# A change to a kernel

A Trainium2 kernel in raw Bass. Each change is traced through the code before it is run; then its result is given, and at the end why.

## The inputs

From the reference program:

~~~python
kernel_name = 'mk_adj_preln_d4_adj_r2_f03cf6'
~~~

The reference program's inputs, by name, type and shape:

~~~text
x: float32 [4096, 128]
adj: float32 [4096, 4096]
L0_gnn_W: float32 [128, 128]
L0_gnn_b: float32 [128]
L1_gnn_W: float32 [128, 128]
L1_gnn_b: float32 [128]
L2_gnn_weight: float32 [128, 128]
L2_gnn_a_l: float32 [128]
L2_gnn_a_r: float32 [128]
L2_gnn_b: float32 [128]
L3_gnn_gat_W: float32 [3, 128, 128]
L3_gnn_gat_a: float32 [3, 256, 1]
L3_gnn_edge_Wih: float32 [384, 128]
L3_gnn_edge_Whh: float32 [384, 128]
L3_gnn_edge_bih: float32 [384]
L3_gnn_edge_bhh: float32 [384]
L3_gnn_node_Wih: float32 [384, 128]
L3_gnn_node_Whh: float32 [384, 128]
L3_gnn_node_bih: float32 [384]
L3_gnn_node_bhh: float32 [384]
~~~

## The kernel

This version passes the check below. Parts that the changes do not touch are left out, as marked.

~~~python
import itertools
from contextlib import ExitStack
import concourse.bass as bass
from concourse import mybir
from concourse.alu_op_type import AluOpType as ALU
ACT = mybir.ActivationFunctionType
AX = mybir.AxisListType
F32 = mybir.dt.float32
F32R = mybir.dt.float32r
BF16 = mybir.dt.bfloat16
I32 = mybir.dt.int32
FP8 = mybir.dt.float8e4
P = 128
N = 4096
T = N // P
W = 512
C = N // W
Q = W // P
G = T // Q
UNIT = Q * W
# ... lines 21 to 27 left out
VCOLS = 3 * HEADS * WINDOWS
ECOLS = 3 * 2 * HEADS + 1
EPAD = 32
SCORES = 2 * HEADS
# ... lines 32 to 35 left out
GROUPS = 8
AHEAD = 2
EARLY = T - 2 * Q
# ... lines 39 to 44 stand in the diff
U_STEPS = 7
EDGE_STEPS = 4
NORM_STEPS, NORM_SUMS, NORM_EXP = 18, 3, 15
# ... lines 48 to 50 left out
def at(c, step, off, size):
    if isinstance(c, int):
        return slice(step * c + off, step * c + off + size)
    return bass.ds(c * step + off, size)
class Steps:
    def __init__(self, eng, sem, k, c):
        self.eng, self.sem, self.k, self.base, self.n = eng, sem, k, c * k, 0
    def inc(self, instruction):
        self.n += 1
        instruction.then_inc(self.sem, 1)
    def link(self, instruction):
        self.inc(instruction)
# ... lines 63 to 72 stand in the diff
            return ctx.enter_context(nc.sbuf_tensor(name, shape, dt))
        def sem(name):
            return ctx.enter_context(nc.semaphore(name))
# ... lines 76 to 78 left out
        bank = [ctx.enter_context(nc.psum_tensor(f"bank{i}", [P, W], F32)) for i in range(8)]
        a_lo = shared("a_lo", [P, G * UNIT], F32R)
        ring = sb("ring", [P, G * UNIT])
        x = sb("x", [P, N])
        s_hi = shared("s_hi", [P, N], F32R)
        reg1 = sb("reg1", [P, N])
        s_lo = shared("s_lo", [P, N], F32R)
        reg2 = sb("reg2", [P, N])
        reg3 = sb("reg3", [P, N + T])
        reg4 = sb("reg4", [P, N + W])
        a_hi = shared("a_hi", [P, 8192], F32R)
        work = sb("work", [P, 8192])
        outT = sb("outT", [P, W])
        hn = sb("hn", [P, W])
        hT = sb("hT", [P, W])
        wts = sb("wts", [P, 10 * P])
        gru = sb("gru", [P, 4 * 3 * P])
        cols = sb("cols", [P, 21])
        diag = sb("diag", [P, T])
        ident = sb("ident", [P, P])
        ident_r = sb("ident_r", [P, P], F32R)
        ones = sb("ones", [P, P])
# ... lines 101 to 105 left out
        b2all = sb("b2all", [P, P])
        wel = sb("wel", [P, P])
        wlr = sb("wlr", [P, 2])
        wa = sb("wa", [P, SCORES])
        gb = sb("gb", [P, 8])
        dinv0 = sb("dinv0", [P, T])
        dinv1 = sb("dinv1", [P, T])
# ... lines 113 to 115 left out
        bnst = sb("bnst", [P, C * 6])
        bnmv = sb("bnmv", [P, 6])
        elr = sb("elr", [P, 2 * T])
# ... lines 119 to 134 left out
        w0t, w1t, w2, w2t = (wts[:, i * P:(i + 1) * P] for i in range(4))
        gat_w = [wts[:, (4 + k) * P:(5 + k) * P] for k in range(HEADS)]
        gat_wt = [wts[:, (7 + k) * P:(8 + k) * P] for k in range(HEADS)]
        def gate_w(cell, hidden, gate):
            i = (2 * cell + hidden) * 3 + gate
            return gru[:, i * P:(i + 1) * P]
        rows = reg4[0:1, 0:2 * P]
        degp = reg4[:, 512:512 + 2 * T]
        deg = reg4[:, 1024:1024 + 7 * T]
# ... lines 144 to 149 stand in the diff
            return bank[b][:, (i % 2) * 256:(i % 2) * 256 + P + 1]
        SP = 7168
        sp_all = work[:, SP:SP + T * EPAD // 2].bitcast(BF16)
        sm_all = work[:, SP + T * EPAD // 2:SP + T * EPAD].bitcast(BF16)
        ucut = work[:, 6144:6144 + 2 * Q * SCORES]
        def plus_minus(region, b):
            both = region[:, b * (UNIT // 2):(b + 1) * (UNIT // 2)]
# ... lines 157 to 185 left out
        spare = ring[:, RING_OUT * UNIT:G * UNIT]
        rden = spare[:, 0:HEADS * W]
        nk = spare[:, 3 * W:6 * W]
        n_temps = [spare[:, (6 + i) * W:(7 + i) * W] for i in range(6)]
# ... lines 190 to 196 stand in the diff
        s_degr = sem("degree_root")
        NODE = ("deg", "agg0", "agg1", "gat")
        s_ln, s_root, s_hturn, s_hT, s_proj, s_pkeep = (
            {p: sem(f"{p}_{what}") for p in NODE}
            for what in ("norm_steps", "norm_root", "h_turned", "hT_kept", "projected", "projection_kept"))
        s_pkeep_act = sem("agg1_projection_kept_act")
# ... lines 203 to 212 stand in the diff
        s_gmm = s_mm["gat"]
        s_hkept = sem("gat_h_kept")
        s_fix = {p: sem(f"{p}_diagonal_cleared") for p in ("edge", "out")}
        s_mask = sem("edge_masks")
        s_stored = [sem(f"masks_stored{b}") for b in range(MASKS)]
        s_mload = [sem(f"masks_loaded{b}") for b in range(MLOADS)]
        s_ee, s_prep, s_ptop, s_vexp = sem("edge_steps"), sem("prep_steps"), sem("prep_top"), sem("prep_exp")
        s_flag = sem("flag_ready")
        s_ne, s_nexp, s_nturn, s_nrow = sem("norm_steps"), sem("norm_exp"), sem("norm_rows_turned"), sem("norm_rows_kept")
        s_relu, s_clamp, s_exp = sem("out_first_clamped"), sem("out_clamped"), sem("out_exp")
        s_y, s_used = sem("out_weights"), sem("out_tile_used")
        s_slow = sem("out_negative_steps")
        s_line = sem("rows_stored")
        s_guards, s_dens = [sem(f"guards_loaded{i}") for i in range(2)], sem("dens_loaded")
        s_nk, s_es = sem("out_sums_kept"), sem("edge_support")
        s_src, s_gm, s_ga, s_gv, s_ct, s_res = ({p: sem(f"{p}_{what}") for p in ("edge", "out")}
                                                for what in ("cell_source", "gates_multiplied", "gates_tanh",
                                                             "gates_steps", "cell_turned", "result"))
        s_store = sem("out_stored")
        def hold(eng):
            eng.sem_inc(s_passed, 1)
        SLOTS = {"agg0": G, "agg1": G, "gat": G, "edge": RING_EDGE, "out": RING_OUT}
        arrival, landed = {}, [0] * G
        for p in SLOTS:
# ... lines 237 to 242 stand in the diff
        def ring_at(p, g, off=0, size=UNIT, c=0):
            slot = (c * G + g) % SLOTS[p]
            return slice(slot * UNIT + off, slot * UNIT + off + size)
        def unit_read(p, n):
            return (s_y, (n + 1) * Q) if p == "out" else (s_mm[p], n + 1)
        PARTS = ("edge", "out")
        def guards_loaded(c):
            return s_guards[c % 2], 16 * (c // 2 + 1)
        block = ctx.enter_context(nc.Block())
        @block.sync
# ... lines 253 to 275 stand in the diff
            def store_masks(n):
                sp.wait_ge(s_mask, n + 1)
                sp.dma_start(masks_d[n * P:(n + 1) * P, :], made[n % MASKS][2]).then_inc(s_stored[n % MASKS], 16)
            def load_masks(n):
                b = n % MLOADS
                if n >= MLOADS:
                    sp.wait_ge(s_mm["norm"], n - MLOADS + 1)
                elif b < MLOADS // 2:
                    sp.wait_ge(s_mm["edge"], C * G)
# ... lines 285 to 291 stand in the diff
                load("edge", n)
            for n in range(C * G):
# ... lines 294 to 296 left out
            for b in range(MASKS):
                sp.wait_ge(s_stored[b], 16 * (C * G // MASKS))
# ... lines 299 to 302 left out
            def spread(first_row, c, dst):
                return sp.dma_start(dst.rearrange("p (k i) -> p k i", k=HEADS),
                                    lines_d[first_row:first_row + HEADS, c * W:(c + 1) * W].unsqueeze(0)
                                    .to_broadcast([P, HEADS, W]))
            def load_guards(c):
                sp.wait_ge(s_line, 16 * (c + 1))
                if c > 1:
                    sp.wait_ge(s_clamp, (c - 1) * T)
                    sp.wait_ge(s_relu, (c - 1) * T)
                spread(0, c, guards_at(c)).then_inc(s_guards[c % 2], 16)
            def load_dens(c):
                if c:
                    sp.wait_ge(s_nk, HEADS * c)
                else:
                    sp.wait_ge(s_mm["norm"], G * C)
                spread(HEADS, c, rden).then_inc(s_dens, 16)
# ... lines 319 to 330 left out
        def _(pool):
            pool.memset(ident[:, :], 0.0).then_inc(s_pc, 1)
            pool.memset(ones[:, :], 1.0).then_inc(s_pc, 1)
            pool.wait_ge(s_pc, 2)
            pool.affine_select(out=ident[:, :], in_=ident[:, :], compare_op=ALU.not_equal, fill=1.0,
                               base=0, pattern=[[-1, P]], channel_multiplier=1).then_inc(s_pc, 1)
        @block.scalar
        def _(act):
# ... lines 339 to 374 stand in the diff
                tiles_ = slice(first, end)
# ... lines 376 to 392 stand in the diff
                    for g in range(G):
                        if c > 1 and g == 1:
                            finish_hT(p, c - 1)
                        if c > 1 and g == 4:
                            project_keep(p, c - 2)
                        if c > 0 and g == 3:
# ... lines 399 to 424 stand in the diff
                act.activation(reg2[:, at(c, W, -W, W)], bank[3][:, :], ACT.Copy).then_inc(s_hT["gat"], 1)
            def keep_h(c):
                act.wait_ge(s_ln["gat"], c * LN_STEPS["gat"])
                act.activation(reg1[:, at(c, W, -W, W)], hn[:, :], ACT.Relu).then_inc(s_hkept, 1)
            for c in range(C):
                for g in range(G):
# ... lines 431 to 451 left out
                    else:
                        act.wait_ge(s_mm["agg1"], G * C - 3 + n)
# ... lines 454 to 545 left out
            for c in range(C):
                for t in range(T):
# ... lines 548 to 564 left out
                    act.activation(tiles(n), tiles(n), ACT.Exp, scale=-1.0).then_inc(s_exp, 1)
# ... lines 566 to 571 left out
        def _(dve):
            def spread(ap, n, axis=2):
                shape = [P, ap.shape[1]]
                shape.insert(axis, n)
                return ap.unsqueeze(axis).to_broadcast(shape)
            s = Steps(dve, s_dc, 2, 0)
            dve.memset(inv32[:, :], 1.0 / 32)
            for b in range(WINDOWS):
                dve.memset(wconst[:, b:b + 1], STEP * b + LIFT)
                dve.memset(wconst[:, WINDOWS + b:WINDOWS + b + 1], float(WINDOWS - b))
            dve.wait_ge(s_pc, 3)
            dve.tensor_scalar(offdiag[:, :], ident[:, :], -1.0, 1.0, ALU.mult, ALU.add)
# ... lines 584 to 590 stand in the diff
                dve.tensor_copy(gb[:, 4 * cell + 2:4 * cell + 3], cols[:, bi + 2:bi + 3])
                last = dve.tensor_copy(gb[:, 4 * cell + 3:4 * cell + 4], cols[:, bh + 2:bh + 3])
            s.link(last)
            s.done()
            gb_v = gb[:, :].rearrange("p (c g) -> p c g", g=4)[:, :, 0:2]
# ... lines 596 to 606 stand in the diff
            def norm_in(s, c):
                for q in range(Q):
                    last = dve.bn_stats(stats[:, q * 6:(q + 1) * 6], x[:, at(c, W, q * P, P)])
                s.link(last)
                hold(dve)
                for q in range(Q):
# ... lines 613 to 665 stand in the diff
                s.done()
            def bn_norm(g):
                if g:
                    dve.wait_ge(s_bnturn, g)
# ... lines 670 to 676 stand in the diff
                    last = dve.scalar_tensor_tensor(xq, bank[2][:, q * P:(q + 1) * P], dinv[:, at(c, Q, q - Q, 1)],
                                                    xq, ALU.mult, ALU.add)
# ... lines 679 to 711 stand in the diff
                            agg_project(p, c - 1)
                        if c > 0 and g == 6:
                            dve.wait_ge(s_hturn[p], c - 1)
                            s.inc(norm_out(s, p, c - 1, c))
                            s.done()
                        dve.wait_ge(s_ahi[p], n + 1)
# ... lines 718 to 731 stand in the diff
                dve.memset(spv[:, :, ECOLS - 1:EPAD], 0.0)
                dve.memset(smv[:, :, ECOLS - 1:ECOLS], 1.0)
                dve.memset(smv[:, :, ECOLS:EPAD], 0.0)
            def gat_nodes_in(c, s):
                e = el02[:, at(c, Q, -Q, Q)]
                dve.wait_ge(s_mm["gat"], c * G)
# ... lines 738 to 745 left out
                for q in range(Q):
                    xq = x[:, at(c, W, q * P - W, P)]
# ... lines 748 to 753 left out
            def gat_nodes_out(c, s):
                if c == 1:
                    dve.wait_ge(s_hturn["agg1"], C)
# ... lines 757 to 761 left out
                s = Steps(dve, s_pkeep["gat"], U_STEPS, c - 1)
# ... lines 763 to 797 left out
                s = Steps(dve, s_ln["gat"], LN_STEPS["gat"], c - 1)
# ... lines 799 to 801 left out
                        sa = Steps(dve, s_ln["agg1"], LN_STEPS["agg1"], C - 1)
# ... lines 803 to 828 left out
            def masks(n):
# ... lines 830 to 838 left out
                src = ring[:, ring_at("edge", g, c=c)]
# ... lines 840 to 869 left out
            def result(p, c):
# ... lines 871 to 873 left out
                for q in range(Q):
                    xq = x[:, at(c, W, q * P - W, P)]
                    dst = xq if p == "edge" else res[:, q * P:(q + 1) * P]
# ... lines 877 to 881 left out
            s = Steps(dve, s_ln["gat"], LN_STEPS["gat"], C - 1)
# ... lines 883 to 890 left out
                    s = Steps(dve, s_gv["edge"], CELL_STEPS, c - 1)
# ... lines 892 to 932 left out
            KW = HEADS * WINDOWS
            s.link(dve.memset(top[:, 16:17], 0.0))
            for part, sign in itertools.product(range(PREP_PARTS), range(2)):
# ... lines 936 to 941 left out
                parts = [v.rearrange("p (t v) -> p t v", v=VCOLS)[:, span, i * KW:(i + 1) * KW] for i in range(3)]
# ... lines 943 to 957 left out
            s = Steps(dve, s_gv["edge"], CELL_STEPS, C - 1)
# ... lines 959 to 1041 left out
            def out_pass(negatives):
                for n in range(AHEAD):
                    clamps(n, negatives)
                for c in range(C):
                    s = Steps(dve, s_gv["out"], CELL_STEPS, c - 1)
                    for t in range(T):
# ... lines 1048 to 1057 left out
                        dve.tensor_tensor(tv, tv, spread(ring[:, ring_at("out", g, q * W, W)], HEADS, 1),
                                          ALU.mult).then_inc(s_y, 1)
# ... lines 1060 to 1082 left out
        @block.tensor
        def _(pe):
            def turn(dst, src, m=P):
# ... lines 1086 to 1104 stand in the diff
                    pe.wait_ge(s_hkept, c)
                    src = reg1[:, at(c, W, -W, W)]
# ... lines 1107 to 1124 stand in the diff
                    pe.wait_ge(s_pkeep_act, c - 1)
                    pe.matmul(bank[5][:, :], wel[:, :], hT[:, :], start=True, stop=True)
                    for q in range(Q):
                        pe.matmul(bank[6][:, 2 * q:2 * q + 2], hT[:, q * P:(q + 1) * P], wlr[:, :],
                                  start=True, stop=True)
                    for q in range(Q):
                        last = pe.matmul(bank[4][:, q * P:(q + 1) * P], hT[:, q * P:(q + 1) * P], w2,
                                         start=True, stop=True)
                else:
                    pe.wait_ge(s_pkeep_act, C)
                    pe.wait_ge(s_pkeep[p], (c - 1) * U_STEPS)
                    for q in range(Q):
# ... lines 1137 to 1151 stand in the diff
                    if c > 1:
                        pe.wait_ge(s_ne, (c - 2) * NORM_STEPS + NORM_SUMS)
                else:
                    pe.wait_ge(s_ln[p], (c - 1) * LN_STEPS[p])
                hold(pe)
                turn(bank[0 if p == "norm" and c == C else 2], outT, m).then_inc(s_turn[p], 1)
            def own_rows(acc, c):
                for q in range(Q):
                    t = c * Q + q
# ... lines 1161 to 1173 stand in the diff
                    for g in range(G):
# ... lines 1175 to 1186 stand in the diff
                        if c == 0 and g == 7 or c > 0 and g == 2:
                            own_rows(acc, c)
                        for q in range(Q):
# ... lines 1190 to 1197 left out
                        last.then_inc(s_mm[p], 1)
                        if c > 1 and g == 0:
                            project(p, c - 1)
                        if c > 0 and g == 0:
                            turn_sum(p, c)
                        if c > 0 and g == 5:
# ... lines 1204 to 1212 stand in the diff
                elif c == 1:
                    pe.wait_ge(s_pkeep_act, C)
                    pe.wait_ge(s_pkeep["agg1"], C)
                else:
                    pe.wait_ge(s_sum["agg1"], C)
                for g in range(G):
# ... lines 1219 to 1233 left out
                    if c > 1 and g == 1:
                        turn_h("gat", c - 1)
                    if c > 1 and g == 3:
# ... lines 1237 to 1242 stand in the diff
                if g == 0:
                    if c > 1:
                        pe.wait_ge(s_sum["edge"], c - 1)
                        pe.wait_ge(s_src["edge"], c - 1)
                    elif c == 1:
                        pe.wait_ge(s_hT["gat"], C)
                    else:
                        pe.wait_ge(s_ln["gat"], (C - 2) * LN_STEPS["gat"] + GAT_TAKEN)
                if c == 0:
                    pe.wait_ge(s_pkeep["gat"], (g + 1) * U_STEPS)
# ... lines 1253 to 1263 left out
                last.then_inc(s_mm["edge"], 1)
            def turn_edge(c):
                pe.wait_ge(s_sum["edge"], c)
# ... lines 1267 to 1272 left out
            def gates(p, c):
# ... lines 1274 to 1278 left out
                src, h, cell = (e_temps if p == "edge" else n_temps)[0], reg2[:, at(c, W, -W, W)], PARTS.index(p)
# ... lines 1280 to 1419 left out
~~~

## The check

Each version is built for the chip and then run in the instruction-level simulator with its race detector on. The run must end, and the outputs must be finite and agree with the reference within bounds. A version can fail by a data race, a semaphore race, a deadlock, NaN or inf, wrong values, a read of memory that it has not written, or a refusal by the build. The simulator fills memory that was never written with NaN and refuses most reads of bytes that still belong to an earlier tile.

## Change 1, to the kernel above

~~~diff
--- before.py
+++ after.py
@@ -39,6 +39,7 @@
 GBUFS = 3
 WINDOW_MIN = 2.3e-19
 ROUND = 12582912.0
+DEG_STEPS, DEG_ROOT = 5, 3
 LN_STEPS = {"deg": 5, "agg0": 6, "agg1": 6, "gat": 11}
 LN_ROOT = {"deg": 3, "agg0": 4, "agg1": 4, "gat": 9}
 GAT_TAKEN = 5
@@ -63,10 +64,6 @@
         self.eng.wait_ge(self.sem, self.base + self.n)
     def done(self):
         assert self.n == self.k, (self.sem, self.n)
-def over_chunks(eng, body):
-    body(0, True)
-    with eng.Fori(1, C) as c:
-        body(c, False)
 def build(nc, x_d, rows_d, cols_d, diag_d, w_d, gru_d, col_d, row_d, masks_d, lines_d, out_d):
     with ExitStack() as ctx:
         def sb(name, shape, dt=F32):
@@ -144,6 +141,8 @@
         def gunit(g):
             b = g % GBUFS
             return work[:, b * UNIT:(b + 1) * UNIT]
+        def layer_hn(c):
+            return (hn, outT)[c % 2]
         xw = reg3[:, :].rearrange("p (t f) -> p t f", f=P + 1)
         def gat_acc(c, i):
             b = (0, 5)[c % 2] + i // 2
@@ -190,7 +189,8 @@
         res = spare[:, 12 * W:13 * W]
         s_passed = sem("waits_passed")
         s_const, s_xin = sem("constants_loaded"), sem("x_loaded")
-        s_rows = [sem(f"row_tile_loaded{i}") for i in range(4)]
+        s_rows = [sem(f"row_half_loaded{i}") for i in range(G)]
+        s_gru = sem("cell_weights_loaded")
         s_unit = [sem(f"unit_loaded{i}") for i in range(G)]
         s_pc, s_dc, s_pw, s_dw = sem("pool_constants"), sem("dve_constants"), sem("weights_made"), sem("weights_kept")
         s_degd, s_dega, s_degs = sem("degree_half_dve"), sem("degree_half_act"), sem("degree_steps")
@@ -203,10 +203,10 @@
         s_scale = {p: sem(f"{p}_scale_steps") for p in ("agg0", "agg1")}
         s_bnstat = sem("bn_statistics")
         s_bn, s_bnroot, s_bnnorm, s_bnturn = sem("bn_steps"), sem("bn_root"), sem("bn_normalised"), sem("bn_turned")
-        s_ahi, s_alo = ({p: sem(f"{p}_unit_{what}") for p in ("agg0", "agg1")} for what in ("high", "low"))
+        s_ahi, s_alo = ({p: sem(f"{p}_unit_{what}") for p in ("agg1",)} for what in ("high", "low"))
         PASSES = ("agg0", "agg1", "gat", "edge", "norm", "out")
         s_mm = {p: sem(f"{p}_unit_multiplied") for p in PASSES}
-        s_sum, s_turn = ({p: sem(f"{p}_{what}") for p in ("agg0", "agg1", "edge", "norm")}
+        s_sum, s_turn = ({p: sem(f"{p}_{what}") for p in ("agg1", "edge", "norm")}
                          for what in ("sum_kept", "sum_turned"))
         s_e02 = sem("gat_exponentials")
         s_gmax, s_grelu, s_gexp, s_gy = sem("gat_max"), sem("gat_relu"), sem("gat_exp"), sem("gat_weights")
@@ -237,6 +237,8 @@
             for n in range(C * G):
                 landed[n % SLOTS[p]] += 16
                 arrival[p, n] = landed[n % SLOTS[p]]
+        def block_unit(g, c):
+            return g * C + c
         def loaded(p, c, g):
             n = c * G + g
             return s_unit[n % SLOTS[p]], arrival[p, n]
@@ -253,23 +255,26 @@
         def _(sp):
             sp.dma_start(x[:, :].rearrange("p (t f) -> p t f", f=P),
                          x_d.rearrange("(t p) f -> p t f", p=P)).then_inc(s_xin, 16)
-            for dst, src in ((wts, w_d), (cols, col_d), (rows, row_d), (gru, gru_d), (diag, diag_d)):
+            for dst, src in ((cols, col_d), (rows, row_d), (wts, w_d), (diag, diag_d)):
                 sp.dma_start(dst[:, :], src).then_inc(s_const, 16)
-            for s in range(4):
-                sp.dma_start(ring[:, s * N:(s + 1) * N], rows_d[s * P:(s + 1) * P, :]).then_inc(s_rows[s], 16)
-            with sp.Fori(1, C) as c:
-                for s in range(4):
-                    sp.wait_ge(s_degd, c * 4 + (s - 3))
-                    sp.wait_ge(s_dega, c * 4 + (s - 3))
-                    sp.dma_start(ring[:, s * N:(s + 1) * N], rows_d[at(c, W, s * P, P), :]).then_inc(s_rows[s], 16)
-            user = {}
+            for g in range(G):
+                for slot in range(G):
+                    t, half = g * Q + slot // 2, slot % 2
+                    if g:
+                        sp.wait_ge(s_mm["agg0"], block_unit(g - 1, slot) + 1)
+                    sp.dma_start(ring[:, slot * UNIT:(slot + 1) * UNIT],
+                                 rows_d[t * P:(t + 1) * P, half * UNIT:(half + 1) * UNIT]).then_inc(s_rows[slot], 16)
+                if g == 0:
+                    sp.dma_start(gru[:, :], gru_d).then_inc(s_gru, 16)
+                for c in range(C):
+                    sp.wait_ge(s_dega if c % 2 else s_degd, g * Q + c // 2 + 1)
+                    n = c * G + g
+                    sp.dma_start(ring[:, c * UNIT:(c + 1) * UNIT],
+                                 cols_d[n * P:(n + 1) * P, :]).then_inc(s_unit[c], 16)
+            user = {c: ("agg0", block_unit(G - 1, c)) for c in range(C)}
             def load(p, n):
                 slot = n % SLOTS[p]
-                if slot in user:
-                    sp.wait_ge(*unit_read(*user[slot]))
-                else:
-                    sp.wait_ge(s_degd, T - 3 + slot // 2)
-                    sp.wait_ge(s_dega, T - 3 + slot // 2)
+                sp.wait_ge(*unit_read(*user[slot]))
                 user[slot] = (p, n)
                 sp.dma_start(ring[:, slot * UNIT:(slot + 1) * UNIT],
                              cols_d[n * P:(n + 1) * P, :]).then_inc(s_unit[slot], 16)
@@ -285,7 +290,7 @@
                 else:
                     sp.wait_ge(s_ct["edge"], C)
                 sp.dma_start(kept[b][2], masks_d[n * P:(n + 1) * P, :]).then_inc(s_mload[b], 16)
-            for p in ("agg0", "agg1", "gat"):
+            for p in ("agg1", "gat"):
                 for n in range(C * G):
                     load(p, n)
             for n in range(RING_EDGE):
@@ -339,36 +344,65 @@
             def root(p, c):
                 act.wait_ge(s_ln[p], c * LN_STEPS[p] + LN_ROOT[p])
                 act.activation(rstd[:, Q:2 * Q], rstd[:, 0:Q], ACT.Sqrt).then_inc(s_root[p], 1)
-            def keep_hT(p, c, first, func):
-                act.wait_ge(s_hturn[p], c + 1)
-                if not first:
-                    act.wait_ge(s_proj[p], c)
-                elif p != "deg":
-                    act.wait_ge(s_proj[NODE[NODE.index(p) - 1]], C)
-                act.activation(hT[:, :], bank[3][:, :], func).then_inc(s_hT[p], 1)
-            def deg_body(c, first):
-                for s in range(4):
-                    act.wait_ge(s_rows[s], c * 16 + 16)
-                    if s or not first:
-                        act.wait_ge(s_dega, c * 4 + s)
-                    act.activation(work[:, 0:N // 2], ring[:, s * N + N // 2:(s + 1) * N], ACT.Copy,
-                                   accum_out=degp[:, at(c, 2 * Q, 2 * s + 1, 1)]).then_inc(s_dega, 1)
-                    if s == 0:
-                        root("deg", c)
-                    if s == 2:
-                        keep_hT("deg", c, first, ACT.Relu)
-            over_chunks(act, deg_body)
-            act.wait_ge(s_degs, 3)
-            act.activation(deg[:, 3 * T:5 * T], deg[:, T:3 * T], ACT.Sqrt).then_inc(s_degr, 1)
             def project_keep(p, c):
                 act.wait_ge(s_proj[p], c + 1)
                 if p == "agg0":
-                    act.activation(reg3[:, at(c, W, 0, W)], bank[4][:, :], ACT.Identity,
+                    act.activation(reg3[:, at(c, W, 0, W)], bank[c][:, :], ACT.Identity,
                                    bias=cols[:, 0:1]).then_inc(s_pkeep[p], 1)
                 else:
                     act.activation(xw[:, at(c, Q, 0, Q), 0:P], bank[4][:, :].rearrange("p (q f) -> p q f", q=Q), ACT.Copy)
                     act.activation(reg4[:, at(c, W, 0, W)], bank[5][:, :], ACT.Copy,
                                    scale=1 - SLOPE).then_inc(s_pkeep_act, 1)
+            def row_sum(t):
+                act.wait_ge(s_rows[2 * (t % Q) + 1], 16 * (t // Q + 1))
+                if t:
+                    act.wait_ge(s_dega, t)
+                slot = 2 * (t % Q) + 1
+                act.activation(work[:, 0:UNIT], ring[:, slot * UNIT:(slot + 1) * UNIT], ACT.Copy,
+                               accum_out=degp[:, 2 * t + 1:2 * t + 2]).then_inc(s_dega, 1)
+            def degree_root(g):
+                act.wait_ge(s_degs, g * DEG_STEPS + DEG_ROOT)
+                d = deg[:, :].rearrange("p (s t) -> p s t", t=T)[:, :, g * Q:(g + 1) * Q]
+                act.activation(d[:, 3:5, :], d[:, 1:3, :], ACT.Sqrt).then_inc(s_degr, 1)
+            def support_hT(c):
+                act.wait_ge(s_hturn["deg"], c + 1)
+                if c:
+                    act.wait_ge(s_proj["deg"], c)
+                act.activation(hT[:, :], bank[6][:, :], ACT.Relu).then_inc(s_hT["deg"], 1)
+            def support_keep(c):
+                act.wait_ge(s_proj["deg"], c + 1)
+                act.activation(reg3[:, c * W:(c + 1) * W], bank[7][:, :], ACT.Copy).then_inc(s_pkeep["deg"], 1)
+            root("deg", 0)
+            for c in range(C):
+                if c == Q:
+                    degree_root(0)
+                if c + 1 < C:
+                    root("deg", c + 1)
+                if c < Q:
+                    row_sum(c)
+                support_hT(c)
+                support_keep(c)
+            for g in range(1, G):
+                for q in range(Q):
+                    row_sum(g * Q + q)
+                degree_root(g)
+            def layer_hT(c):
+                act.wait_ge(s_hturn["agg0"], c + 1)
+                act.wait_ge(s_proj["deg"] if c == 0 else s_proj["agg0"], c if c else C)
+                act.activation(hT[:, :], bank[c][:, :], ACT.Relu).then_inc(s_hT["agg0"], 1)
+            for c in range(C):
+                if c > 2:
+                    project_keep("agg0", c - 3)
+                if c > 1:
+                    layer_hT(c - 2)
+                root("agg0", c)
+            project_keep("agg0", C - 3)
+            layer_hT(C - 2)
+            project_keep("agg0", C - 2)
+            layer_hT(C - 1)
+            project_keep("agg0", C - 1)
+            act.wait_ge(s_bn, 2)
+            act.activation(bnmv[:, 3:4], bnmv[:, 2:3], ACT.Sqrt).then_inc(s_bnroot, 1)
             def exponentials(first, end):
                 act.wait_ge(s_pkeep["agg1"], end // Q)
                 v = elr[:, 2 * first:2 * end].rearrange("p (t h) -> p h t", h=2)
@@ -376,17 +410,17 @@
                 act.activation(el02[:, tiles_], v[:, 0, :], ACT.Exp, scale=SLOPE).then_inc(s_e02, 1)
                 act.activation(er02[:, tiles_], v[:, 1, :], ACT.Copy, scale=SLOPE).then_inc(s_e02, 1)
                 act.activation(er08[:, tiles_], v[:, 1, :], ACT.Copy, scale=1 - SLOPE).then_inc(s_e02, 1)
-            for p in ("agg0", "agg1"):
+            for p in ("agg1",):
                 def finish_hT(p, c):
                     act.wait_ge(s_hturn[p], c)
-                    act.wait_ge(s_proj["deg" if p == "agg0" else "agg0"], C)
+                    act.wait_ge(s_proj["agg0"], C)
                     act.wait_ge(s_proj[p], c - 1)
                     act.activation(hT[:, :], bank[3][:, :], ACT.Relu).then_inc(s_hT[p], 1)
                 def keep_sum(p, c):
                     act.wait_ge(s_mm[p], c * G)
                     if c > 1:
                         act.wait_ge(s_turn[p], c - 1)
-                    elif p == "agg1":
+                    else:
                         act.wait_ge(s_bnturn, C)
                     act.activation(outT[:, :], bank[(c - 1) % 2][:, :], ACT.Copy).then_inc(s_sum[p], 1)
                 for c in range(C):
@@ -399,26 +433,17 @@
                             keep_sum(p, c)
                         if c > 0 and g == 5:
                             root(p, c - 1)
-                        if p == "agg1" and c == C - 1 and g == 6:
+                        if c == C - 1 and g == 6:
                             exponentials(0, EARLY)
                         act.wait_ge(*loaded(p, c, g))
                         if g >= 4 or c:
                             act.wait_ge(s_mm[p], c * G + (g - 3))
-                        elif p == "agg1":
-                            act.wait_ge(s_mm["agg0"], G * C - 3 + g)
                         elif g == 0:
                             act.wait_ge(s_dega, T)
                         act.activation(a_hi[:, (g % 4) * UNIT:(g % 4 + 1) * UNIT],
                                        ring[:, ring_at(p, g)], ACT.Copy).then_inc(s_ahi[p], 1)
                 finish_hT(p, C - 1)
                 keep_sum(p, C)
-                if p == "agg0":
-                    project_keep(p, C - 2)
-                    root(p, C - 1)
-                    finish_hT(p, C)
-                    project_keep(p, C - 1)
-                    act.wait_ge(s_bn, 2)
-                    act.activation(bnmv[:, 3:4], bnmv[:, 2:3], ACT.Sqrt).then_inc(s_bnroot, 1)
             act.wait_ge(s_pkeep_act, EARLY // Q)
             def store_hT(c):
                 act.wait_ge(s_hturn["gat"], c)
@@ -584,7 +609,7 @@
             dve.tensor_copy(ident_r[:, :], ident[:, :])
             s.inc(dve.tensor_reduce(select[:, :], ident[:, :].rearrange("p (q m) -> p m q", q=Q)[:, 0:ECOLS, :],
                                     AX.X, ALU.add))
-            dve.wait_ge(s_const, 16 * 5)
+            dve.wait_ge(s_const, 16 * 4)
             for cell in range(2):
                 bi, bh = 9 + 6 * cell, 12 + 6 * cell
                 dve.tensor_tensor(gb[:, 4 * cell:4 * cell + 2], cols[:, bi:bi + 2], cols[:, bh:bh + 2], ALU.add)
@@ -596,11 +621,11 @@
             s = Steps(dve, s_dw, 2, 0)
             s.inc(dve.tensor_scalar(gb_v, gb_v, 0.5, None, ALU.mult))
             dve.wait_ge(s_pw, 1)
-            dve.tensor_copy(wlr[:, :], bank[7][:, 0:2])
-            dve.tensor_copy(wel[:, :], bank[7][:, 0:1].to_broadcast([P, P]))
+            dve.tensor_copy(wlr[:, :], bank[1][:, 0:2])
+            dve.tensor_copy(wel[:, :], bank[1][:, 0:1].to_broadcast([P, P]))
             dve.tensor_copy(wa[:, :].rearrange("p (h k) -> p h k", h=2),
-                            bank[7][:, 2:2 + SCORES].rearrange("p (k h) -> p h k", h=2))
-            s.inc(dve.tensor_copy(b2all[:, :], bank[6][:, 0:P]))
+                            bank[1][:, 2:2 + SCORES].rearrange("p (k h) -> p h k", h=2))
+            s.inc(dve.tensor_copy(b2all[:, :], bank[0][:, 0:P]))
             s.done()
             def per_tile(ap):
                 return ap.rearrange("p (q f) -> p q f", q=Q)
@@ -613,53 +638,80 @@
                     last = dve.bn_aggr(mv[:, q * 2:(q + 1) * 2], stats[:, q * 6:(q + 1) * 6])
                 s.link(last)
                 s.inc(dve.tensor_scalar(rstd[:, 0:Q], mv[:, 1:2 * Q:2], EPS, None, ALU.add))
-            def norm_out(s, p, c, cc):
+            def norm_out(s, p, c, cc, dst=hn):
                 dve.wait_ge(s_root[p], cc)
                 s.link(dve.reciprocal(rstd[:, 2 * Q:3 * Q], rstd[:, Q:2 * Q]))
                 for q in range(Q):
-                    last = dve.tensor_scalar(hn[:, q * P:(q + 1) * P], x[:, at(c, W, q * P, P)],
+                    last = dve.tensor_scalar(dst[:, q * P:(q + 1) * P], x[:, at(c, W, q * P, P)],
                                              mv[:, 2 * q:2 * q + 1], rstd[:, 2 * Q + q:2 * Q + q + 1],
                                              ALU.subtract, ALU.mult)
                 return last
             dve.wait_ge(s_xin, 16)
-            def deg_body(c, first):
+            def row_sum(t):
+                slot = 2 * (t % Q)
+                dve.wait_ge(s_rows[slot], 16 * (t // Q + 1))
+                dve.tensor_reduce(degp[:, 2 * t:2 * t + 1], ring[:, slot * UNIT:(slot + 1) * UNIT],
+                                  AX.X, ALU.add).then_inc(s_degd, 1)
+            def degrees(g):
+                s = Steps(dve, s_degs, DEG_STEPS, g)
+                dve.wait_ge(s_degd, (g + 1) * Q)
+                dve.wait_ge(s_dega, (g + 1) * Q)
+                tiles_ = slice(g * Q, (g + 1) * Q)
+                parts = degp[:, :].rearrange("p (t h) -> p h t", h=2)
+                d = [deg[:, i * T + g * Q:i * T + (g + 1) * Q] for i in range(5)]
+                both = deg[:, :].rearrange("p (s t) -> p s t", t=T)[:, :, tiles_]
+                s.link(dve.tensor_tensor(d[0], parts[:, 0, tiles_], parts[:, 1, tiles_], ALU.add))
+                s.link(dve.tensor_scalar(d[0], d[0], 1.0, None, ALU.add))
+                dve.tensor_scalar(d[2], d[0], 1.0e-30, None, ALU.max)
+                s.inc(dve.scalar_tensor_tensor(d[1], d[0], 0.0, d[0], ALU.is_equal, ALU.add))
+                dve.wait_ge(s_degr, g + 1)
+                s.link(dve.reciprocal(both[:, 5:7, :], both[:, 3:5, :]))
+                dve.scalar_tensor_tensor(dinv0[:, tiles_], d[0], 0.0, both[:, 5, :], ALU.not_equal, ALU.mult)
+                s.link(dve.scalar_tensor_tensor(dinv1[:, tiles_], d[0], 0.0, both[:, 6, :], ALU.is_gt, ALU.mult))
+                s.done()
+                dve.wait_ge(s_pkeep["deg"], g + 1)
+                dve.tensor_tensor(per_tile(reg1[:, g * W:(g + 1) * W]), per_tile(reg3[:, g * W:(g + 1) * W]),
+                                  spread(dinv0[:, tiles_], P), ALU.mult).then_inc(s_scale["agg0"], 1)
+            for c in range(C):
                 s = Steps(dve, s_ln["deg"], LN_STEPS["deg"], c)
-                for t in range(4):
-                    if t == 0:
-                        norm_in(s, c)
-                    if t == 1:
-                        if not first:
-                            dve.wait_ge(s_hturn["deg"], c)
-                        s.inc(norm_out(s, "deg", c, c + 1))
-                        s.done()
-                    dve.wait_ge(s_rows[t], c * 16 + 16)
-                    dve.tensor_reduce(degp[:, at(c, 2 * Q, 2 * t, 1)], ring[:, t * N:t * N + N // 2],
-                                      AX.X, ALU.add).then_inc(s_degd, 1)
-                dve.wait_ge(s_proj["deg"], c + 1)
-                dve.tensor_copy(reg3[:, at(c, W, 0, W)], bank[4][:, :]).then_inc(s_pkeep["deg"], 1)
-            over_chunks(dve, deg_body)
-            s = Steps(dve, s_degs, 5, 0)
-            dve.wait_ge(s_degd, T)
-            dve.wait_ge(s_dega, T)
-            degp_v = degp[:, :].rearrange("p (t h) -> p h t", h=2)
-            s.link(dve.tensor_tensor(deg[:, 0:T], degp_v[:, 0, :], degp_v[:, 1, :], ALU.add))
-            s.link(dve.tensor_scalar(deg[:, 0:T], deg[:, 0:T], 1.0, None, ALU.add))
-            dve.tensor_scalar(deg[:, 2 * T:3 * T], deg[:, 0:T], 1.0e-30, None, ALU.max)
-            s.inc(dve.scalar_tensor_tensor(deg[:, T:2 * T], deg[:, 0:T], 0.0, deg[:, 0:T], ALU.is_equal, ALU.add))
-            dve.wait_ge(s_degr, 1)
-            s.link(dve.reciprocal(deg[:, 5 * T:7 * T], deg[:, 3 * T:5 * T]))
-            dve.scalar_tensor_tensor(dinv0[:, :], deg[:, 0:T], 0.0, deg[:, 5 * T:6 * T], ALU.not_equal, ALU.mult)
-            s.link(dve.scalar_tensor_tensor(dinv1[:, :], deg[:, 0:T], 0.0, deg[:, 6 * T:7 * T], ALU.is_gt, ALU.mult))
-            s.done()
-            def scale(p, g):
-                s = Steps(dve, s_scale[p], 3, g)
-                dinv = (dinv0 if p == "agg0" else dinv1)[:, g * Q:(g + 1) * Q]
-                if p == "agg0":
-                    src = reg3[:, g * W:(g + 1) * W]
-                else:
-                    dve.wait_ge(s_bnturn, g + 1)
-                    src = bank[2][:, :]
-                s.link(dve.tensor_tensor(per_tile(hn[:, :]), per_tile(src), spread(dinv, P), ALU.mult))
+                norm_in(s, c)
+                if c:
+                    dve.wait_ge(s_hturn["deg"], c)
+                s.inc(norm_out(s, "deg", c, c + 1))
+                s.done()
+                if c < Q:
+                    row_sum(c)
+                if c == Q:
+                    degrees(0)
+            for g in range(1, G):
+                for q in range(Q):
+                    row_sum(g * Q + q)
+                degrees(g)
+            def layer_stats(c):
+                dve.wait_ge(s_pkeep["agg0"], c + 1)
+                dve.bn_stats(bnst[:, 6 * c:6 * c + 6], reg3[:, c * W:(c + 1) * W]).then_inc(s_bnstat, 1)
+            for c in range(C):
+                s = Steps(dve, s_ln["agg0"], LN_STEPS["agg0"], c)
+                dve.wait_ge(s_mm["agg0"], block_unit(G - 1, c) + 1)
+                for q in range(Q):
+                    xq = x[:, c * W + q * P:c * W + (q + 1) * P]
+                    last = dve.scalar_tensor_tensor(xq, bank[c][:, q * P:(q + 1) * P],
+                                                    dinv0[:, c * Q + q:c * Q + q + 1], xq, ALU.mult, ALU.add)
+                s.link(last)
+                norm_in(s, c)
+                if c > 3:
+                    layer_stats(c - 4)
+                if c > 1:
+                    dve.wait_ge(s_hturn["agg0"], c - 1)
+                s.inc(norm_out(s, "agg0", c, c + 1, layer_hn(c)))
+                s.done()
+            for c in range(C - 4, C):
+                layer_stats(c)
+            def scale(g):
+                s = Steps(dve, s_scale["agg1"], 3, g)
+                dve.wait_ge(s_bnturn, g + 1)
+                s.link(dve.tensor_tensor(per_tile(hn[:, :]), per_tile(bank[2][:, :]),
+                                         spread(dinv1[:, g * Q:(g + 1) * Q], P), ALU.mult))
                 s.link(dve.tensor_copy(s_hi[:, g * W:(g + 1) * W], hn[:, :]))
                 s.link(dve.tensor_tensor(s_lo[:, g * W:(g + 1) * W], hn[:, :],
                                         s_hi[:, g * W:(g + 1) * W].bitcast(F32), ALU.subtract))
@@ -670,7 +722,7 @@
                 dve.tensor_scalar(outT[:, :], reg3[:, g * W:(g + 1) * W], bnmv[:, 0:1], bnmv[:, 5:6],
                                   ALU.subtract, ALU.mult).then_inc(s_bnnorm, 1)
             def agg_nodes_in(p, c, s):
-                dinv = dinv0 if p == "agg0" else dinv1
+                dinv = dinv1
                 dve.wait_ge(s_turn[p], c)
                 for q in range(Q):
                     xq = x[:, at(c, W, q * P - W, P)]
@@ -679,33 +731,28 @@
                 s.link(last)
                 norm_in(s, c - 1)
             def agg_project(p, c):
-                if p == "agg0":
-                    dve.wait_ge(s_pkeep[p], c)
-                    dve.bn_stats(bnst[:, at(c, 6, -6, 6)], reg3[:, at(c, W, -W, W)]).then_inc(s_bnstat, 1)
-                else:
-                    dve.wait_ge(s_proj[p], c)
-                    dve.tensor_copy(elr[:, at(c, 2 * Q, -2 * Q, 2 * Q)], bank[6][:, 0:2 * Q]).then_inc(s_pkeep[p], 1)
-            for p in ("agg0", "agg1"):
-                if p == "agg1":
-                    s = Steps(dve, s_bn, 4, 0)
-                    dve.wait_ge(s_bnstat, C)
-                    s.link(dve.bn_aggr(bnmv[:, 0:2], bnst[:, :]))
-                    s.inc(dve.tensor_scalar(bnmv[:, 2:3], bnmv[:, 1:2], float(N) / (N - 1), None, ALU.mult))
-                    dve.wait_ge(s_bnroot, 1)
-                    s.link(dve.tensor_scalar(bnmv[:, 4:5], bnmv[:, 3:4], 1.0e-6, None, ALU.add))
-                    s.link(dve.reciprocal(bnmv[:, 5:6], bnmv[:, 4:5]))
-                    s.done()
-                    bn_norm(0)
+                dve.wait_ge(s_proj[p], c)
+                dve.tensor_copy(elr[:, at(c, 2 * Q, -2 * Q, 2 * Q)], bank[6][:, 0:2 * Q]).then_inc(s_pkeep[p], 1)
+            s = Steps(dve, s_bn, 4, 0)
+            dve.wait_ge(s_bnstat, C)
+            s.link(dve.bn_aggr(bnmv[:, 0:2], bnst[:, :]))
+            s.inc(dve.tensor_scalar(bnmv[:, 2:3], bnmv[:, 1:2], float(N) / (N - 1), None, ALU.mult))
+            dve.wait_ge(s_bnroot, 1)
+            s.link(dve.tensor_scalar(bnmv[:, 4:5], bnmv[:, 3:4], 1.0e-6, None, ALU.add))
+            s.link(dve.reciprocal(bnmv[:, 5:6], bnmv[:, 4:5]))
+            s.done()
+            bn_norm(0)
+            for p in ("agg1",):
                 for c in range(C):
                     s = Steps(dve, s_ln[p], LN_STEPS[p], c - 1)
-                    if p == "agg1" and c == 1:
+                    if c == 1:
                         dve.memset(xw[:, :, P:P + 1], 1.0)
                     for g in range(G):
                         n = c * G + g
                         if c == 0:
-                            if p == "agg1" and g + 1 < G:
+                            if g + 1 < G:
                                 bn_norm(g + 1)
-                            scale(p, g)
+                            scale(g)
                         if c > 0 and g == 4:
                             agg_nodes_in(p, c, s)
                         if c > 1 and g == 5:
@@ -718,14 +765,6 @@
                         dve.tensor_tensor(a_lo[:, ring_at(p, g)], ring[:, ring_at(p, g)],
                                           a_hi[:, (g % 4) * UNIT:(g % 4 + 1) * UNIT].bitcast(F32),
                                           ALU.subtract).then_inc(s_alo[p], 1)
-                if p == "agg0":
-                    agg_project(p, C - 1)
-                    s = Steps(dve, s_ln[p], LN_STEPS[p], C - 1)
-                    agg_nodes_in(p, C, s)
-                    dve.wait_ge(s_hturn[p], C - 1)
-                    s.inc(norm_out(s, p, C - 1, C))
-                    s.done()
-                    agg_project(p, C)
             spv, smv = (a.rearrange("p (t e) -> p t e", e=EPAD) for a in (sp_all, sm_all))
             def clear_tables():
                 dve.wait_ge(s_mm["agg1"], G * C)
@@ -1086,19 +1125,19 @@
                 for q in range(Q):
                     last = pe.transpose(dst[:, q * m:(q + 1) * m], src[0:m, q * P:(q + 1) * P], ident[0:m, 0:m])
                 return last
-            pe.wait_ge(s_const, 16 * 5)
+            pe.wait_ge(s_const, 16 * 4)
             pe.wait_ge(s_pc, 3)
-            pe.matmul(bank[6][:, 0:P], ones[0:1, :], rows[0:1, P:2 * P], start=True, stop=True)
-            pe.matmul(bank[7][:, 0:2], w2t, cols[:, 1:3], start=True, stop=True)
+            pe.matmul(bank[0][:, 0:P], ones[0:1, :], rows[0:1, P:2 * P], start=True, stop=True)
+            pe.matmul(bank[1][:, 0:2], w2t, cols[:, 1:3], start=True, stop=True)
             for k in range(HEADS):
-                last = pe.matmul(bank[7][:, 2 + 2 * k:4 + 2 * k], gat_wt[k], cols[:, 3 + 2 * k:5 + 2 * k],
+                last = pe.matmul(bank[1][:, 2 + 2 * k:4 + 2 * k], gat_wt[k], cols[:, 3 + 2 * k:5 + 2 * k],
                                  start=True, stop=True)
             last.then_inc(s_pw, 1)
             def turn_h(p, c):
                 pe.wait_ge(s_ln[p], c * LN_STEPS[p])
-                if not (isinstance(c, int) and c == 1):
+                if c > 1:
                     pe.wait_ge(s_hT[p], c - 1)
-                elif p != "deg":
+                else:
                     pe.wait_ge(s_hT[NODE[NODE.index(p) - 1]], C)
                 src = hn
                 if p == "gat":
@@ -1107,18 +1146,7 @@
                 turn(bank[3], src).then_inc(s_hturn[p], 1)
             def project(p, c):
                 pe.wait_ge(s_hT[p], c)
-                if p == "deg":
-                    if not (isinstance(c, int) and c == 1):
-                        pe.wait_ge(s_pkeep[p], c - 1)
-                    for q in range(Q):
-                        o = bank[4][:, q * P:(q + 1) * P]
-                        pe.matmul(o, ones[0:1, :], rows[0:1, 0:P], start=True, stop=False)
-                        last = pe.matmul(o, hT[:, q * P:(q + 1) * P], w0t, start=False, stop=True)
-                elif p == "agg0":
-                    pe.wait_ge(s_pkeep["deg"], C)
-                    pe.wait_ge(s_pkeep[p], c - 1)
-                    last = pe.matmul(bank[4][:, :], w1t, hT[:, :], start=True, stop=True)
-                elif p == "agg1":
+                if p == "agg1":
                     pe.wait_ge(s_pkeep["agg0"], C)
                     pe.wait_ge(s_dw, 2)
                     pe.wait_ge(s_pkeep[p], c - 1)
@@ -1137,15 +1165,62 @@
                         last = pe.matmul(bank[4][:, q * SCORES:(q + 1) * SCORES], reg2[:, at(c, W, q * P - W, P)],
                                          wa[:, :], start=True, stop=True)
                 last.then_inc(s_proj[p], 1)
-            def deg_body(c, first):
-                turn_h("deg", c + 1)
-                project("deg", c + 1)
-            pe.wait_ge(s_ln["deg"], LN_STEPS["deg"])
-            turn(bank[3], hn).then_inc(s_hturn["deg"], 1)
-            project("deg", 1)
-            with pe.Fori(2, C + 1) as c:
-                turn_h("deg", c)
-                project("deg", c)
+            def support(c):
+                pe.wait_ge(s_ln["deg"], (c + 1) * LN_STEPS["deg"])
+                if c:
+                    pe.wait_ge(s_hT["deg"], c)
+                turn(bank[6], hn).then_inc(s_hturn["deg"], 1)
+                pe.wait_ge(s_hT["deg"], c + 1)
+                if c:
+                    pe.wait_ge(s_pkeep["deg"], c)
+                for q in range(Q):
+                    o = bank[7][:, q * P:(q + 1) * P]
+                    pe.matmul(o, ones[0:1, :], rows[0:1, 0:P], start=True, stop=False)
+                    last = pe.matmul(o, hT[:, q * P:(q + 1) * P], w0t, start=False, stop=True)
+                last.then_inc(s_proj["deg"], 1)
+            def block(g, c):
+                pe.wait_ge(s_scale["agg0"], g + 1)
+                pe.wait_ge(s_unit[c], 16 * (g + 1))
+                for q in range(Q):
+                    for i in range(Q):
+                        o, t = bank[c][:, i * P:(i + 1) * P], g * Q + q
+                        last = pe.matmul(o, ring[:, c * UNIT + q * W + i * P:c * UNIT + q * W + (i + 1) * P],
+                                         reg1[:, t * P:(t + 1) * P], start=t == 0 and i == 0,
+                                         stop=t == T - 1 and i == Q - 1)
+                    if q == 0 and g == c:
+                        for i in range(Q):
+                            t = c * Q + i
+                            pe.matmul(bank[c][:, i * P:(i + 1) * P], ident[:, :], reg1[:, t * P:(t + 1) * P],
+                                      start=False, stop=False)
+                last.then_inc(s_mm["agg0"], 1)
+            def layer_turn(c):
+                pe.wait_ge(s_ln["agg0"], (c + 1) * LN_STEPS["agg0"])
+                turn(bank[c], layer_hn(c)).then_inc(s_hturn["agg0"], 1)
+            def layer_project(c):
+                pe.wait_ge(s_hT["agg0"], c + 1)
+                pe.matmul(bank[c][:, :], w1t, hT[:, :], start=True, stop=True).then_inc(s_proj["agg0"], 1)
+            for c in range(Q):
+                support(c)
+            for g in range(G):
+                for c in range(C):
+                    if g == 0 and c == 0:
+                        pe.wait_ge(s_dw, 2)
+                    if g == 0 and c == 6:
+                        pe.wait_ge(s_hT["deg"], C)
+                    if g == 0 and c == 7:
+                        pe.wait_ge(s_pkeep["deg"], C)
+                    block(g, c)
+                    if g == 0 and c < C - Q:
+                        support(Q + c)
+                    if g == G - 1 and c > 2:
+                        layer_project(c - 3)
+                    if g == G - 1 and c > 1:
+                        layer_turn(c - 2)
+            layer_project(C - 3)
+            layer_turn(C - 2)
+            layer_project(C - 2)
+            layer_turn(C - 1)
+            layer_project(C - 1)
             def turn_sum(p, c, m=P):
                 pe.wait_ge(s_sum[p], c)
                 if p == "norm":
@@ -1161,13 +1236,13 @@
                     o = acc[:, q * P:(q + 1) * P]
                     pe.matmul(o, s_hi[:, t * P:(t + 1) * P], ident_r[:, :], start=False, stop=False)
                     pe.matmul(o, s_lo[:, t * P:(t + 1) * P], ident_r[:, :], start=False, stop=False)
-            for p in ("agg0", "agg1"):
+            for p in ("agg1",):
                 def turn_bn(g):
                     pe.wait_ge(s_bnnorm, g + 1)
                     if g:
                         pe.wait_ge(s_scale["agg1"], 3 * (g - 1) + 1)
                     else:
-                        pe.wait_ge(s_ln["agg0"], C * LN_STEPS["agg0"])
+                        pe.wait_ge(s_pkeep["agg0"], C)
                     turn(bank[2], outT).then_inc(s_bnturn, 1)
                 for c in range(C):
                     acc = bank[c % 2]
@@ -1175,12 +1250,10 @@
                         if g == 0:
                             if c > 1:
                                 pe.wait_ge(s_sum[p], c - 1)
-                            elif p == "agg1":
-                                pe.wait_ge(s_sum["agg0"], C - 1 + c)
                         if c == 0:
-                            if p == "agg1" and g == 0:
+                            if g == 0:
                                 turn_bn(0)
-                            if p == "agg1" and g + 1 < G:
+                            if g + 1 < G:
                                 turn_bn(g + 1)
                             pe.wait_ge(s_scale[p], 3 * (g + 1))
                         pe.wait_ge(s_alo[p], c * G + g + 1)
@@ -1204,9 +1277,6 @@
                             turn_h(p, c)
                 project(p, C - 1)
                 turn_sum(p, C)
-                if p == "agg0":
-                    turn_h(p, C)
-                    project(p, C)
             for c in range(C):
                 if c > 1:
                     pe.wait_ge(s_ln["gat"], (c - 2) * LN_STEPS["gat"] + GAT_TAKEN)
@@ -1237,6 +1307,7 @@
                         project("gat", c - 1)
             turn_h("gat", C - 1)
             project("gat", C - 1)
+            pe.wait_ge(s_gru, 16)
             def edge_unit(n):
                 c, g, b = n // G, n % G, n % MASKS
                 eacc, nacc = bank[c % 2], bank[2 + c % 2]
~~~

### Trace

1. Hunks in order.
- Constants: adds `DEG_STEPS, DEG_ROOT = 5, 3` and removes `over_chunks`.
- Buffers: `layer_hn` alternates `hn` and `outT`.
- Semaphores: `s_rows` goes from 4 to 8, `s_gru` is new, and the agg0 keys of `s_ahi`, `s_alo`, `s_sum` and `s_turn` go (net +1).
- SP: row halves and column units share the eight ring slots, and `gru` leaves `s_const`.
- ACT: row sums, degree roots, support and layer copies are unrolled. `project_keep("agg0")` reads `bank[c]`.
- DVE: `degrees(g)` scales into `reg1`. The layer loop reads `bank[c]`, and `scale` becomes agg1 only.
- PE: constants move to banks 0 and 1, support uses banks 6 and 7, and `block(g, c)` accumulates chunk c in `bank[c]`. Layer turn and project reuse `bank[c]`. A `s_gru` wait comes before the edge pass.

2. Ring, g=0. Slot s gets tile s//2, half s%2. DVE `row_sum(t)` reads slot 2(t%4) and ACT reads slot 2(t%4)+1, each waiting 16*(t//4+1) on that slot's semaphore. Column unit c then overwrites slot c after `s_dega if c % 2 else s_degd` reaches g*4+c//2+1. For c=5 that is `s_dega` >= 3, the ACT read of tile 2, slot 5. For c=7 it is `s_dega` >= 4. The parity matches the reader each time.

3. Ring, g=3 and g=7. Row slot 2 at g=3 waits `s_mm["agg0"]` >= 2*8+2+1 = 19, which is block(2,2), the last reader. After g=7, `user[c]` is ("agg0", 56+c), so agg1's load waits 57+c. `s_unit[c]` has received 8*16 = 128, and `arrival` still counts agg0 as 64 units over 8 slots, also 128. The first agg1 wait is therefore 144, which agrees. Only one DMA per semaphore is in flight: each successor is issued behind a consumer of its predecessor.

4. Does losing `gru` from `s_const` leave a short or endless wait? Four transfers remain (cols, rows, wts, diag) and both printed waits became `16 * 4`. The gate weights are matmul operands, and PE waits `s_gru` >= 16 before `edge_unit`. The gate bodies are left out.

5. Start-up deadlock? PE runs support(0..3), then block(0,0) waits `s_scale` >= 1.
- DVE reaches `degrees(0)` inside c=4, after norm_in(4), `s_hturn` >= 4 (support(3)) and `s_root` >= 5. ACT issues root(4) in its c=3 trip, before row_sum(3).
- `degrees(0)` needs `s_dega` >= 4 (ACT c=3) and `s_degr` >= 1. ACT's first act at c=4 is degree_root(0), waiting `s_degs` >= 3, and DVE has given link, link, inc = 3. `s_pkeep["deg"]` >= 1 is long past.
- Block(0,0) runs, then support(4) waits `s_ln` 25, satisfied by DVE c=4. ACT root(5) needs norm_in(5), which DVE issues without needing PE. The cycle does not form.

6. Steady groups. Row sums for g wait on blocks of g-1, which wait on scale g and on units of g-1, both earlier. Block(0,6) waits `s_hT["deg"]` >= 8 and block(0,7) waits `s_pkeep["deg"]` >= 8. Support(7) is issued after block(0,3), before either, so bank 6 and bank 7 are free of ACT reads when overwritten. Banks 0 and 1 are freed by `s_dw` >= 2.

7. Degree arithmetic. `s.link` gives 1 and 2, the d[1] inc gives 3, reciprocal 4, dinv1 5, equal to `DEG_STEPS`. ACT writes slabs 3 and 4 of group g's four columns, and DVE reciprocates them into 5 and 6. Each same-engine read-after-write sits behind a link or, for `degp`, the `s_degd` wait, including `dinv0`, which completes before the waited `dinv1`. The Trainium skill names such a semaphore as a cure, and it is there. The `reg3` chunk comes from ACT behind `s_pkeep["deg"]` >= g+1.

8. Block arithmetic. A ring slice [128 k, 128 nodes] as stationary and a `reg1` tile [128 k, 128 features] as moving give node-major sums. The old form gave feature-major sums and turned them. The identity term adds tile c*4+i at g==c, after `s_scale` >= c+1, so it is written. C = G = 8, so each chunk meets it once.

9. Do the written bits lose a partial sum? `start=t == 0 and i == 0` issues once per bank. The Trainium skill (PSUM) says that clears the bits of the whole bank, and the other regions then overwrite on first touch and add afterwards. For c=0, g=0 the identity follows all four first matmuls, so it adds. No other start enters `bank[c]` until the turn: support stays in banks 6 and 7 and ends before block(0,6). Only region 3 carries stop, which the skill says has no effect.

10. Layer pipeline, c=0. DVE waits `s_mm` >= 57, updates x (1), norm_in makes 2, 3, 4 = `LN_ROOT`, then reciprocal 5 and normalise 6. Layer_turn(0) waits 6 and overwrites bank 0 after DVE's read. ACT reads it after `s_hturn` >= 1, project waits `s_hT` >= 1, and keep waits `s_proj` >= 1. Each bank has a full handoff, and other engines meanwhile use other banks.

11. c=5. DVE norm_in(5), then layer_stats(1) waits `s_pkeep` >= 2. ACT keeps chunk 1 in trip 4, before root(4). PE makes project(1) after block(7,4), waiting hT(1), which is ACT trip 3. DVE then waits `s_hturn` >= 4, turn(3), issued by PE at trip 5 and needing only DVE c=3. Writing `outT` for 5 is safe, since 3 was its previous content. Tail: PE issues project 5, turn 6, project 6, turn 7, project 7, and ACT waits on them in that same order. No cycle.

12. `hT` overwrite: layer_hT(0) waits `s_proj["deg"]` >= 8, later ones `s_proj["agg0"]` >= c. `hn` at c=0 was last read by support(7)'s turn, and `s_mm` 57 is a later completion of PE, whose matmuls finish in program order.

13. Handover to agg1. turn_bn(0) now waits `s_pkeep["agg0"]` >= 8, covering ACT's reads of all banks, so accumulators 0 and 1 and bank 2 are free. bn_norm(0) writes `outT` after the stats waited `s_pkeep` 8, which follows turn(7). `s_hi` and `s_lo` writes follow `s_bnturn`, after every block. `a_hi` slot 0 shares `work` with the row-sum scratch, guarded by `s_dega` >= T; slots 1 to 3 were untouched. turn_h("agg1",1) waits `s_hT["agg0"]` >= 8.

14. Legality: fp32 operands from SBUF, 128 output columns per matmul, and one PSUM input per DVE instruction. Whether left-out lines still name a removed key or `over_chunks` cannot be seen.

15. Weighing: nothing printed breaks. The riskiest access is the shared-bank accumulation, closed by `start=t == 0 and i == 0`. Next is the shared ring slot, closed by `sp.wait_ge(s_mm["agg0"], block_unit(g - 1, slot) + 1)`. The forecast is a pass, with residual doubt about unseen lines.

Verdict before the run: it passes the check (chance of passing: 85 in 100).

### Result

The version passed the check. It also gave the right result on a Trainium2 chip.

## Why change 1 passed

A near version deadlocked:

~~~text
DeadlockException: Deadlock detected!
simulate(): machine quiescent with 10 timeline(s) still parked — deadlock:
  Core 0: ACT waits for DVE, DVE waits for ACT.
  The program has branches, so an instruction said to be still to come may never run.
  Core 0: ACT is stuck at I-1173 (Activation, kernel.py:346): deg_norm_steps (Sem128) is 25 and must be >= 28. DVE I-4063 (BNStats, kernel.py:634) would add 1, but comes 8 instructions after I-4053, where DVE is stuck; 14 more instructions would add to it.
[cut]
~~~

From that version to this one:

~~~diff
--- before.py
+++ after.py
@@ -375,10 +375,10 @@
             root("deg", 0)
             for c in range(C):
+                if c == Q:
+                    degree_root(0)
                 if c + 1 < C:
                     root("deg", c + 1)
                 if c < Q:
                     row_sum(c)
-                if c == Q:
-                    degree_root(0)
                 support_hT(c)
                 support_keep(c)
~~~

The easiest place to break is the first degree group, where ACT and DVE alternate. DVE finishes chunk 4 of the first normalisation, which brings the count to 5*5 = 25, and then runs `degrees(0)`. There it stops at `dve.wait_ge(s_degr, g + 1)` before issuing `norm_in(s, 5)`. ACT must therefore issue `degree_root(0)` before it waits for chunk 5. The order in its loop does that: `if c == Q: degree_root(0)` stands before `root("deg", c + 1)`.

The near version had these reversed. At c=4 ACT waited in `root("deg", 5)` for 5*5+3 = 28, and the message reports 25 against 28. The missing counts come from `norm_in` of chunk 5, and the message puts the first BNStats increment 8 instructions beyond DVE's stop at I-4053. That stop is likely the `s_degr` wait; the message names no semaphore for it. With the present order, `degree_root(0)` needs only `s_degs` >= 3, which DVE posts before it waits.

The deciding rule comes from the code and the message: an engine's stream is in order, so a wait must not stand ahead of the instruction that frees its producer. The run on the chip also gave the right result.

The trace in hindsight. The forecast was right. Step 5 decided it: it puts `degree_root(0)` as ACT's first act at c=4, counts `s_degs` to 3, and then places root(5) behind it.

Step 11 is false in "needing only DVE c=3". In PE's order, turn(3) also stands behind `layer_project(2)`, which waits for `s_hT["agg0"]` >= 3, given by ACT in trip 4. No cycle follows.

Step 14 is false in "128 output columns per matmul": `layer_project` writes all 512 columns of `bank[c]`, and the products into `bank[1]` write 2.

Step 13 rested on the left-out body of `shared` for which buffers overlap. The result settles the doubt of step 14 that unseen lines might name a removed key.

To carry over. When two engines' unrolled loops are interleaved with a side computation that passes between them, write out both orders at the trip where it enters, and check that each engine issues what the other waits for before any wait of its own that the other can satisfy only after receiving it.
